# A change to a kernel

A Trainium2 kernel in raw Bass. Each change is traced through the code before it is run; then its result is given, and at the end why.

## The inputs

From the reference program:

~~~python
kernel_name = 'mk_xattn_ffn_d1_seqx_r2_393e41'
_drawn_inputs = setup_inputs
def setup_inputs(seed: int=0):
    np.random.seed(seed)
    _w = jnp.asarray
    def _rec_inputs():
        import jax
        import jax.numpy as jnp
        _rk = jax.random.key(seed)
        x = -0.0003929 + 0.9999 * jax.random.normal(jax.random.fold_in(_rk, 1), (32, 512, 512), jnp.float32)
        _lenS = 512 - jax.random.randint(jax.random.fold_in(_rk, 7), (32,), 0, max(1, 512 // 4) + 1, jnp.int32)
        _lenS2 = 512 - jax.random.randint(jax.random.fold_in(_rk, 8), (32,), 0, max(1, 512 // 4) + 1, jnp.int32)
        _ctx_1024P = jax.random.normal(jax.random.fold_in(_rk, 11), (32, 16, 512), jnp.float32)
        _ctx_1024c = jax.random.dirichlet(jax.random.fold_in(_rk, 511), 0.3 * jnp.ones((16,), jnp.float32), (32, 512))
        _ctx_1024t = jnp.einsum('bsk,bkd->bsd', _ctx_1024c, _ctx_1024P)
        _ctx_1024t = _ctx_1024t * jax.lax.rsqrt(jnp.mean(jnp.square(_ctx_1024t)) + 1e-12) * 0.953939
        ctx_1024 = -1.52775e-05 + 0.999936 * (_ctx_1024t + 0.3 * jax.random.normal(jax.random.fold_in(_rk, 611), (32, 512, 512), jnp.float32))
        return (x, ctx_1024)
    x, ctx_1024 = _rec_inputs()
    def _L0_xattn_setup():
        import jax, jax.numpy as jnp
        import numpy as np
        DIM = 512
        key = jax.random.key(seed)
        k1, k2, k3, k4 = jax.random.split(key, 4)
        decoder_states = jax.random.normal(k1, (32, 256, DIM), dtype=jnp.float32)
        encoder_states = jax.random.normal(k2, (32, 512, DIM), dtype=jnp.float32)
        bound = 1.0 / np.sqrt(2 * DIM)
        mlp_weight = jax.random.uniform(k3, (1, 2 * DIM), minval=-bound, maxval=bound, dtype=jnp.float32)
        mlp_bias = jax.random.uniform(k4, (1,), minval=-bound, maxval=bound, dtype=jnp.float32)
        return {'decoder_states': decoder_states, 'encoder_states': encoder_states, 'step': 0, 'mlp_weight': mlp_weight, 'mlp_bias': mlp_bias}
    _L0_xattn_all = _L0_xattn_setup()
    _L0_xattn_in = {k: v for k, v in _L0_xattn_all.items() if k in ('mlp_weight', 'mlp_bias')}
    del _L0_xattn_all
    def _L0_ffn_setup():
        import jax, jax.numpy as jnp
        import numpy as np
        B, S, H, E = (2, 4096, 512, 8)
        SCALE = 0.5
        key = jax.random.key(seed)
        k1, k2 = jax.random.split(key)
        x = jax.random.normal(k1, (B, S, H), dtype=jnp.float32)
        gate_w = jax.random.normal(k2, (E, H), dtype=jnp.float32) * 0.02
        coeff = SCALE * (1.0 + 0.05 * jnp.arange(E, dtype=jnp.float32))
        expert_w = coeff[:, None, None] * jnp.eye(H, dtype=jnp.float32)
        return {'x': x, 'gate_w': gate_w, 'expert_w': expert_w}
    _L0_ffn_all = _L0_ffn_setup()
    _L0_ffn_in = {k: v for k, v in _L0_ffn_all.items() if k in ('gate_w', 'expert_w')}
    del _L0_ffn_all
    return {'x': x, 'ctx_1024': ctx_1024, 'L0_xattn_mlp_weight': _L0_xattn_in['mlp_weight'], 'L0_xattn_mlp_bias': _L0_xattn_in['mlp_bias'], 'L0_ffn_gate_w': _L0_ffn_in['gate_w'], 'L0_ffn_expert_w': _L0_ffn_in['expert_w']}
def setup_inputs(seed=0):
    import zlib
    import numpy as np
    out = dict(_drawn_inputs(seed))
    spreads = {}
    factors = {}
    for name, (base, spread) in spreads.items():
        noise = np.random.default_rng([zlib.crc32(name.encode()), seed]).standard_normal(out[name].shape)
        drawn = base * np.exp(spread * noise) if base else spread * noise
        out[name] = jnp.asarray(drawn.astype(out[name].dtype))
    for name, factor in factors.items():
        out[name] = (out[name] * factor).astype(out[name].dtype)
    return out
~~~

## The kernel

This version passes the check below. Parts that the changes do not touch are left out, as marked.

~~~python
import concourse.bass as bass
from concourse import mybir
from contextlib import ExitStack
import numpy as np
FP32 = mybir.dt.float32
FP16 = mybir.dt.float16
BF16 = mybir.dt.bfloat16
I32 = mybir.dt.int32
U32 = mybir.dt.uint32
ALU = mybir.AluOpType
ACT = mybir.ActivationFunctionType
AX = mybir.AxisListType
P = 128
B, S, H, E = 32, 512, 512, 8
N = B * S
HC = H // P
TS = 8
STEP_TOKENS = TS * P
NS = N // STEP_TOKENS
NG = (N + E * (P - 1)) // P // TS + 1
QUEUE = N + P
DUMMY = E * QUEUE
ENTRIES = DUMMY + TS * P
# ... lines 24 to 28 left out
def constants():
# ... lines 30 to 49 left out
    at, cols, out = 0, {}, []
    for name, a in parts.items():
        a = np.broadcast_to(np.asarray(a, np.float32), (P, np.asarray(a).shape[1]))
        cols[name] = (at, at + a.shape[1])
        at += a.shape[1]
        out.append(a)
    return np.ascontiguousarray(np.concatenate(out, 1)), cols
ROUTE = ["scores_copied", "enc_copied", "stat_diff", "stat_sum", "enc_hi", "enc_rest", "enc_mid",
         "enc_parts", "enc_rows0", "enc_rows1", "stat_diff2", "var4", "scores", "best", "is_best",
# ... lines 59 to 65 stand in the diff
    x_rows = x.rearrange("b s h -> (b s) h")
    out_rows = out.rearrange("b s h -> (b s) h")
    queue = nc.dram_tensor("queue", [ENTRIES, 2], I32, kind="Internal").ap()
    with ExitStack() as stack:
        def sb(name, shape, dt):
            return stack.enter_context(nc.sbuf_tensor(name, shape, dt))
        def pb(name, shape, dt):
            return stack.enter_context(nc.psum_tensor(name, shape, dt))
        def sem(name):
            return stack.enter_context(nc.semaphore(name))
        cst = sb("cst", [P, const.shape[1]], FP32)
        def table(name):
            return cst[:, cols[name][0]:cols[name][1]]
# ... lines 79 to 82 left out
        w_hi = sb("w_hi", [P, E, HC * H], FP16)
        w_lo = sb("w_lo", [P, E, HC * H], FP16)
# ... lines 85 to 90 left out
        w_max = sb("w_max", [P, E], FP32)
# ... lines 92 to 94 left out
        w_scale = sb("w_scale", [P, E], I32)
        w_unscale = sb("w_unscale", [P, E], I32)
# ... lines 97 to 126 left out
        entry = sb("entry", [P, TS], U32)
# ... lines 128 to 132 left out
        done = sb("done", [P, E], FP32)
# ... lines 134 to 137 left out
        chosen = sb("chosen", [P, TS, E], FP32)
        start0 = sb("start0", [P, E], FP32)
        start1 = sb("start1", [P, E], FP32)
# ... lines 141 to 146 stand in the diff
        pick_scale = sb("pick_scale", [P, NG * TS], FP32)
        meta = sb("meta", [P, TS, 2], I32)
        batch_no = sb("batch_no", [P, TS], I32)
        oh = sb("oh", [P, TS // 2, P], BF16)
        ohT = sb("ohT", [P, TS, P], BF16)
        x_got = sb("x_got", [P, TS, H], FP32)
        x1 = sb("x1", [P, TS, H], FP32)
# ... lines 154 to 162 left out
        ids_mix = sb("ids_mix", [P, TS], U32)
        ids_out = sb("ids_out", [P, TS], U32)
        ln2 = sb("ln2", [P, 2, H], FP32)
        hiT = sb("hiT", [P, 2, HC * P], FP16)
# ... lines 167 to 172 stand in the diff
        ps_route = pb("ps_route", [P, 512], FP32)
        ps_bcast = pb("ps_bcast", [P, H], FP32)
        ps_lnT = pb("ps_lnT", [P, HC * P], FP32)
        ps_mm = pb("ps_mm", [P, 2, H], FP32)
# ... lines 177 to 182 left out
        small_in = sem("small_in")
        gate_in = sem("gate_in")
        queue_fill = sem("queue_fill")
        queue_filled = sem("queue_filled")
        tables_set = sem("tables_set")
        rows_clear = sem("rows_clear")
        gate_chain = sem("gate_chain")
        gate_T = sem("gate_T")
        w_in = [sem(f"w_in{k}") for k in range(2)]
        w_maxed = sem("w_maxed")
        w_allmax = sem("w_allmax")
        w_chain = sem("w_chain")
        w_T = sem("w_T")
        w_hi_set = sem("w_hi_set")
        w_lo_set = sem("w_lo_set")
        got_clear = sem("got_clear")
# ... lines 199 to 205 left out
        route = sem("route")
        enc_scored = sem("enc_scored")
        enc_rowed = sem("enc_rowed")
        ranked = sem("ranked")
        std1_set = sem("std1_set")
        queued = sem("queued")
# ... lines 212 to 217 stand in the diff
        batch_set = sem("batch_set")
        oh_set = sem("oh_set")
        oh_T = sem("oh_T")
        oh_T_copied = sem("oh_T_copied")
        enc_bcast = sem("enc_bcast")
        x1_set = sem("x1_set")
# ... lines 224 to 233 left out
        res_set = sem("res_set")
        stored = [sem(f"stored{k}") for k in range(4)]
        def route_at(s, name):
# ... lines 237 to 246 stand in the diff
            return not isinstance(k, int) or k > 0
        block = stack.enter_context(nc.Block())
        @block.sync
        def _(sp):
            sp.dma_start(cst[:, :], const).then_inc(const_in, 16)
            sp.wait_ge(rows_clear, 1)
            sp.dma_start(g_rows[0:E, :], gate_w).then_inc(gate_in, 16)
            sp.dma_start(g_rows[E:E + 1, :], mlp_weight[:, H:2 * H]).then_inc(gate_in, 16)
# ... lines 255 to 260 left out
            def alone(semaphore, value):
                sp.wait_ge(semaphore, value)
                sp.sem_inc(sp_waited, 1)
            def load_half(s, h):
                if later(s):
                    alone(x_T, tile_no(s - 1, 4 * h + 4))
                    alone(x_stats, tile_no(s - 1, 4 * h + 4))
                    alone(ctx_dotted, tile_no(s - 1, 4 * h + 4))
                src = 2 * s + h
                for dst, dram, arrived in ((x_in, x, x_loaded[h]), (c_in, ctx, c_loaded[h])):
# ... lines 271 to 304 stand in the diff
                step(t)
            for t in range(NS - 1, NG + 4):
                step(t)
            for k in range(4):
                sp.wait_ge(stored[k], 16 * (NG * TS // 4))
        @block.gpsimd
# ... lines 311 to 328 stand in the diff
                                        bounds_check=ENTRIES - 1, oob_is_err=False).then_inc(queued, 16)
            def gather(g, j):
                if later(g):
                    plain(tile_no(g - 1, j + 1), x1_set)
                plain(16 * (g + 1), meta_in[j])
                pool.indirect_dma_start(x_got[:, j, :], None, x_rows,
                                        bass.IndirectOffsetOnAxis(ap=meta[:, j, 0:1].bitcast(U32), axis=0),
                                        bounds_check=N - 1, oob_is_err=False).then_inc(got[j], 16)
            def scatter(g, j):
                plain(half_at(KEEP, g + 1, j // 4, "ids_out"), keep)
                plain(tile_no(g, j + 1), res_set)
# ... lines 340 to 359 stand in the diff
            with pool.Fori(5, NS) as t:
                step(t)
            for t in range(NS, NG + 4):
                step(t)
            scatter(NG - 1, 7)
# ... lines 365 to 376 stand in the diff
                    act.wait_ge(stats, half_at(STATS, g - 1, h, "rstd"))
                nc.scalar.activation(x1_std[:, 4 * h:4 * h + 4], x1_ss[:, 4 * h:4 * h + 4], ACT.Sqrt,
                                     bias=eps[:, :], scale=1.0 / H).then_inc(std2_set, 1)
            def std_x(s):
                act.wait_ge(route, route_at(s, "var4"))
                nc.scalar.activation(st_std[:, :], st_var4[:, :], ACT.Sqrt, bias=eps[:, :],
                                     scale=0.25).then_inc(std1_set, 1)
# ... lines 384 to 389 left out
            def square(g, j):
                n = tile_no(g, j)
                act.wait_ge(nmean_set, n + 1)
                if later(g):
                    act.wait_ge(std2_set, 2 * (g - 1) + j // 4 + 1)
                if j >= 1 or later(g):
                    act.wait_ge(squared, n)
                nc.scalar.activation(junk_a[:, :], x1[:, j, :], ACT.Square, bias=x1_nmean[:, j:j + 1],
                                     accum_out=x1_ss[:, j:j + 1]).then_inc(squared, 1)
            def high(g, j):
                n = tile_no(g, j)
                act.wait_ge(ln_T, n + 1)
                if j >= 2 or later(g):
                    act.wait_ge(multiplied, n - 1)
                nc.scalar.activation(hiT[:, j % 2, :], ps_lnT[:, :], ACT.Copy).then_inc(hi_set, 1)
            def make_base(g, j):
                n = tile_no(g, j)
                act.wait_ge(stats, half_at(STATS, g, j // 4, "base_bias"))
                if j >= 4 or later(g):
                    act.wait_ge(res_set, n - 3)
                nc.scalar.activation(base[:, j % 4, :], x1[:, j, :], ACT.Identity,
                                     bias=base_bias[:, j:j + 1], scale=base_scale[:, j:j + 1])\
                  .then_inc(base_set, 1)
            def normalise(g, j):
                n = tile_no(g, j)
                act.wait_ge(stats, half_at(STATS, g, j // 4, "base_bias"))
                if j >= 2 or later(g):
                    act.wait_ge(ln_T, n - 1)
                nc.scalar.activation(ln2[:, j % 2, :], x1[:, j, :], ACT.Identity,
                                     bias=ln_bias[:, j:j + 1], scale=ln_scale[:, j:j + 1])\
                  .then_inc(ln2_set, 1)
            def copy_ohT(g, h):
                act.wait_ge(oh_T, 2 * g + h + 1)
                if later(g):
                    act.wait_ge(enc_bcast, tile_no(g - 1, 4 * h + 4))
                nc.scalar.activation(ohT[:, 4 * h:4 * h + 4, :], ps_ohT[:, :, :], ACT.Copy)\
# ... lines 426 to 451 stand in the diff
                step(t)
            for t in range(NS, NG + 4):
                step(t)
        @block.tensor
        def _(pe):
            pe.wait_ge(const_in, 16)
            ident = table("ident")
            pe.wait_ge(gate_chain, 3)
# ... lines 460 to 478 stand in the diff
                if j >= 1 or later(g):
                    pe.wait_ge(lo_set, n)
                for c in range(HC):
                    last = nc.tensor.transpose(ps_lnT[:, c * P:(c + 1) * P],
                                               ln2[:, j % 2, c * P:(c + 1) * P], ident)
                last.then_inc(ln_T, 1)
            def spread_enc(g, j):
                n = tile_no(g, j)
                if j % 4 == 0:
# ... lines 488 to 495 stand in the diff
            def transpose_x(s, j):
                n = tile_no(s, j)
                if j % 4 == 0:
                    pe.wait_ge(x_loaded[j // 4], 16 * (s + 1))
                if j >= 1 or later(s):
                    pe.wait_ge(x_T_copied, n)
                for c in range(HC):
                    last = nc.tensor.transpose(ps_xT[:, c * P:(c + 1) * P],
                                               x_in[:, j, c * P:(c + 1) * P], ident)
                last.then_inc(x_T, 1)
            def score(s, j):
# ... lines 507 to 510 left out
                for c in range(HC):
                    last = nc.tensor.matmul(ps_sc[:, j, :], xT[:, j % 2, c * P:(c + 1) * P], gates[:, c, :],
                                            start=(c == 0), stop=(c == HC - 1))
                last.then_inc(scored, 1)
            def score_enc(s):
                pe.wait_ge(route, route_at(s, "enc_rows1"))
                for b in range(2):
                    for c in range(HC):
                        last = nc.tensor.matmul(ps_es[:, b, :],
                                                enc_now[:, 4 * b + c:4 * b + c + 1].to_broadcast([P, P]),
                                                gates[:, c, 0:E], start=(c == 0), stop=(c == HC - 1))
# ... lines 522 to 528 stand in the diff
                    for b in range(2):
                        last = nc.tensor.matmul(ps_enc[:, c * P:(c + 1) * P],
                                                enc_lhs[:, 4 * b + c, :, :].rearrange("p k b -> p (k b)"),
                                                ident_b[:, :], start=(b == 0), stop=(b == 1))
                last.then_inc(enc_rowed, 1)
            def rank_tokens(s):
                pe.wait_ge(route, route_at(s, "onehot"))
                for k in range(TS + 1):
                    last = nc.tensor.matmul(ps_rank.rearrange("p t e -> p (t e)"),
# ... lines 538 to 540 left out
                last.then_inc(ranked, 1)
            def transpose_onehot(g, h):
# ... lines 543 to 550 stand in the diff
            def multiply(g, j):
                n = tile_no(g, j)
                pe.wait_ge(hi_set, n + 1)
                pe.wait_ge(lo_set, n + 1)
                if j >= 2 or later(g):
                    pe.wait_ge(res_set, n - 1)
                if j == 0:
                    pe.wait_ge(pick, pick_at(g, "expert"))
                pe.wait_ge(tables_set, 1)
                e = pe.value_load(pick_expert[0:1, bass.ds(n, 1)], min_val=0, max_val=E - 1)
                k = 0
                for c in range(HC):
                    at = slice(c * H, (c + 1) * H)
                    xs = slice(c * P, (c + 1) * P)
                    for lhs, w in ((hiT, w_hi), (hiT, w_lo), (loT, w_hi)):
                        last = nc.tensor.matmul(ps_mm[:, j % 2, :], lhs[:, j % 2, xs],
                                                w[:, bass.ds(e, 1), at].rearrange("p a h -> p (a h)"),
                                                start=(k == 0), stop=(k == 3 * HC - 1))
                        k += 1
# ... lines 570 to 586 stand in the diff
                        enc_to_rows(t - 1)
                    if i == 3 and on(t - 1, NS):
# ... lines 589 to 594 stand in the diff
                step(t)
            with pe.Fori(5, NS) as t:
                step(t)
            for t in range(NS, NG + 4):
                step(t)
        @block.vector
        def _(dve):
            tt, ts, cp = nc.vector.tensor_tensor, nc.vector.tensor_scalar, nc.vector.tensor_copy
            stt, reduce = nc.vector.scalar_tensor_tensor, nc.vector.tensor_reduce
# ... lines 604 to 616 left out
            cp(next_ids[:, :], table("first_ids")).then_inc(tables_set, 1)
            dve.wait_ge(tables_set, 1)
            dve.wait_ge(gate_in, 32)
            reduce(g_sum[:, :], g_rows[:, :], AX.X, ALU.add).then_inc(gate_chain, 1)
            dve.wait_ge(gate_chain, 1)
            ts(g_sum[:, :], g_sum[:, :], -1.0 / H, None, ALU.mult).then_inc(gate_chain, 1)
            dve.wait_ge(gate_chain, 2)
            ts(g_rows[:, :], g_rows[:, :], g_sum[:, :], None, ALU.add).then_inc(gate_chain, 1)
# ... lines 625 to 635 stand in the diff
                    .then_inc(w_chain, 1)
                dve.wait_ge(w_chain, 6 * e + 1)
# ... lines 638 to 656 stand in the diff
                if gap == 0:
                    dve.wait_ge(scored, tile_no(s, TS))
                    cp(sc[:, :, :], ps_sc).then_inc(route, 1)
                    dve.wait_ge(ctx_dotted, tile_no(s, TS))
                    if later(s):
                        dve.wait_ge(enc_scored, s)
                    cp(enc_now[:, :], enc_col[:, :]).then_inc(route, 1)
                    dve.wait_ge(x_stats, tile_no(s, TS))
# ... lines 665 to 709 left out
            def route_slot2(s, gap):
# ... lines 711 to 717 left out
                if gap == 2:
# ... lines 719 to 721 left out
                    tt(onehot, key[:, :, :], best_key[:, :].unsqueeze(2).to_broadcast([P, TS, E]),
                       ALU.is_equal).then_inc(route, 1)
                if gap == 3:
                    dve.wait_ge(std1_set, s + 1)
                    nc.vector.reciprocal(st_rstd[:, :], st_std[:, :]).then_inc(route, 1)
                if gap == 4:
                    routed(s, "rstd")
# ... lines 729 to 736 stand in the diff
                    routed(s, "d_scaled")
                    if later(s):
                        dve.wait_ge(queued, 16 * TS * s)
                    ts(payload[:, :, 1].bitcast(FP32), st_d[:, :], bias[:, :], None, ALU.add).then_inc(route, 1)
                    cp(payload[:, :, 0], next_ids[:, :]).then_inc(route, 1)
# ... lines 742 to 757 left out
            def picked(g, name):
                dve.wait_ge(pick, pick_at(g, name))
            def spread(ap):
                return ap.unsqueeze(1).to_broadcast([P, TS, E])
# ... lines 762 to 794 left out
            def pick_slot5(g, gap):
                here = bass.ds(tile_no(g, 0), TS)
                if gap == 0:
                    picked(g, "start_terms")
                    reduce(start_f[:, :], start_t[:, :, :], AX.X, ALU.add).then_inc(pick, 1)
                    picked(g, "start_f")
                    tt(pick_entry[:, here], start_f[:, :], table("pick_entry"), ALU.add).then_inc(pick, 1)
                if gap == 1:
                    ts(pick_expert[:, here], expert_f[:, :], float(E - 1), None, ALU.min).then_inc(pick, 1)
                    reduce(taken[:, :], chosen[:, :, :].rearrange("p i e -> p e i"), AX.X, ALU.add)\
                        .then_inc(pick, 1)
# ... lines 806 to 816 stand in the diff
                at = slice(4 * h, 4 * h + 4)
                dve.wait_ge(std2_set, 2 * g + h + 1)
                nc.vector.reciprocal(x1_rstd[:, at], x1_std[:, at]).then_inc(stats, 1)
                if later(g):
                    dve.wait_ge(base_set, tile_no(g - 1, 4 * h + 4))
                    dve.wait_ge(ln2_set, tile_no(g - 1, 4 * h + 4))
                stats_done(g, h, "rstd")
                ts(ln_scale[:, at], x1_rstd[:, at], float(1 << LN_SHIFT), None, ALU.mult).then_inc(stats, 1)
                stt(ln_bias[:, at], x1_nmean[:, at], float(1 << LN_SHIFT), x1_rstd[:, at], ALU.mult, ALU.mult)\
# ... lines 826 to 832 stand in the diff
                        dve.wait_ge(stored[k], 16 * (2 * (g - 2) + h + 1))
# ... lines 834 to 844 stand in the diff
                at = slice(4 * h, 4 * h + 4)
                ts(batch_no[:, at], meta[:, at, 0], S.bit_length() - 1, None, ALU.logical_shift_right)\
                    .then_inc(batch_set, 1)
                dve.wait_ge(batch_set, 2 * g + h + 1)
                if h or later(g):
                    dve.wait_ge(oh_T, 2 * g + h)
                tt(oh[:, :, :], table("batch_of_col").unsqueeze(1).to_broadcast([P, 4, P]),
                   batch_no[:, at].unsqueeze(2).to_broadcast([P, 4, P]), ALU.is_equal).then_inc(oh_set, 1)
            def mix(g, j):
                n = tile_no(g, j)
                dve.wait_ge(enc_bcast, n + 1)
                dve.wait_ge(got[j], 16 * (g + 1))
                if later(g):
                    dve.wait_ge(base_set, tile_no(g - 1, j + 1))
                    dve.wait_ge(ln2_set, tile_no(g - 1, j + 1))
                    dve.wait_ge(squared, tile_no(g - 1, j + 1))
                stt(x1[:, j, :], x_got[:, j, :], meta[:, j, 1:2].bitcast(FP32), ps_bcast[:, :],
                    ALU.add, ALU.add, accum_out=x1_sum[:, j:j + 1]).then_inc(x1_set, 1)
            def negative_mean(g, j):
                dve.wait_ge(x1_set, tile_no(g, j) + 1)
                ts(x1_nmean[:, j:j + 1], x1_sum[:, j:j + 1], -1.0 / H, None, ALU.mult).then_inc(nmean_set, 1)
            def low(g, j):
                n = tile_no(g, j)
                dve.wait_ge(hi_set, n + 1)
                if j >= 2 or later(g):
                    dve.wait_ge(multiplied, n - 1)
                tt(loT[:, j % 2, :], ps_lnT[:, :], hiT[:, j % 2, :], ALU.subtract).then_inc(lo_set, 1)
            def finish(g, j):
                n = tile_no(g, j)
# ... lines 874 to 880 stand in the diff
                    ALU.mult, ALU.add).then_inc(res_set, 1)
            def dot_ctx(s, j):
                if j % 4 == 0:
                    dve.wait_ge(c_loaded[j // 4], 16 * (s + 1))
                if later(s):
                    dve.wait_ge(route, route_at(s - 1, "enc_copied"))
                stt(c_in[:, j, :], c_in[:, j, :], 1.0, w_enc[:, :], ALU.mult, ALU.mult,
                    accum_out=enc_col[:, j:j + 1]).then_inc(ctx_dotted, 1)
            def halves_stats(s, j):
                if j % 4 == 0:
                    dve.wait_ge(x_loaded[j // 4], 16 * (s + 1))
# ... lines 892 to 901 stand in the diff
                    if on(t - 2, NG):
                        if i == 4:
                            pick_slot4(t - 2, gap, isinstance(t, int) and t >= NS)
                        if i == 5:
# ... lines 906 to 934 stand in the diff
                step(t)
            for t in range(NS, NG + 4):
                step(t)
            finish(NG - 1, TS - 1)
# ... lines 939 to 955 left out
~~~

## The check

Each version is built for the chip and then run in the instruction-level simulator with its race detector on. The run must end, and the outputs must be finite and agree with the reference within bounds. A version can fail by a data race, a semaphore race, a deadlock, NaN or inf, wrong values, a read of memory that it has not written, or a refusal by the build. The simulator fills memory that was never written with NaN and refuses most reads of bytes that still belong to an earlier tile. The race detector takes semaphore waits and drains, with what follows from them, as order. Queue order serves between TensorE's matmuls and transposes, except in the row-tile case below; on another engine it does not order a compute instruction's write after an earlier compute instruction's read, whatever the distance. It also counts as data races, when nothing orders them, two engines on one PSUM bank and 32-partition quadrant, reads included; two matmuls from different row tiles of one tiling mode into one bank and quadrant; and two Pool instructions in which different Q7 cores both read or both write the same 16 partitions, the cores being counted from each operand's start partition. A wait on an engine's compute instruction covers its earlier compute instructions. Most reads of SBUF or PSUM bytes last written under another tensor's name are refused, padding included.

## Change 1, to the kernel above

~~~diff
--- before.py
+++ after.py
@@ -59,7 +59,8 @@
          "key", "best_key", "onehot", "rstd", "d_scaled", "enc_table", "payload_d", "payload",
          "next_ids", "rank", "rank_own", "counts", "entry_f", "entry"]
 PICK = ["full_i", "full", "avail", "prefix_terms", "prefix", "passed", "start0", "expert_f", "start1",
-        "chosen", "start_terms", "start_f", "entry", "expert", "taken", "done", "scale_terms", "scale"]
+        "chosen", "start_terms", "start_f", "entry", "expert", "taken", "done"]
+SCALE = ["is_expert", "scale_terms", "scale"]
 STATS = ["rstd", "ln_scale", "ln_bias", "base_scale", "base_bias"]
 KEEP = ["ids_out", "ids_mix"]
 def build(nc, x, ctx, mlp_weight, mlp_bias, gate_w, expert_w, const, cols, out):
@@ -141,6 +142,7 @@
         start_t = sb("start_t", [P, TS, E], FP32)
         start_f = sb("start_f", [P, TS], FP32)
         taken = sb("taken", [P, E], FP32)
+        is_expert = sb("is_expert", [P, TS, E], FP32)
         scale_t = sb("scale_t", [P, TS, E], FP32)
         pick_entry = sb("pick_entry", [P, NG * TS], I32)
         pick_expert = sb("pick_expert", [P, NG * TS], I32)
@@ -167,6 +169,7 @@
         loT = sb("loT", [P, 2, HC * P], FP16)
         base = sb("base", [P, 4, H], FP32)
         res = sb("res", [P, 4, H], FP32)
+        w_stage = (base, res)
         ps_xT = pb("ps_xT", [P, HC * P], FP32)
         ps_scores = pb("ps_scores", [P, 512], FP32)
         ps_rows = pb("ps_rows", [P, 512], FP32)
@@ -212,6 +215,7 @@
         pool_waited = sem("pool_waited")
         sp_waited = sem("sp_waited")
         pick = sem("pick")
+        scale = sem("scale")
         meta_in = [sem(f"meta_in{j}") for j in range(TS)]
         got = [sem(f"got{j}") for j in range(TS)]
         keep = sem("keep")
@@ -237,10 +241,20 @@
             return s * len(ROUTE) + (ROUTE.index(name) + 1)
         def pick_at(g, name):
             return g * len(PICK) + (PICK.index(name) + 1)
+        def scale_at(g, name):
+            return g * len(SCALE) + (SCALE.index(name) + 1)
         def half_at(chain, g, h, name):
             return (2 * g + h) * len(chain) + (chain.index(name) + 1)
         def tile_no(g, j):
             return g * TS + j
+        def mixed(t, i):
+            return t - 3 + (i - 2) // TS, (i - 2) % TS
+        def ahead(t, i, k):
+            return t - 4 + (i + k) // TS, (i + k) % TS
+        def prepared(t, i):
+            if isinstance(t, int) and t < E // 2 and i >= 4:
+                return [(2 * t + (i - 4) // 2, 2 * (i % 2) + k) for k in range(2)]
+            return []
         def on(k, count):
             return not isinstance(k, int) or 0 <= k < count
         def later(k):
@@ -271,34 +285,41 @@
                     sp.dma_start(dst[:, 4 * h:4 * h + 4, :],
                                  dram[bass.ds(src, 1), :, :].rearrange("a (j p) h -> p (a j) h", p=P))\
                       .then_inc(arrived, 16)
+            def load_weights(e):
+                if e >= 2:
+                    alone(w_lo_set, HC * (e - 1))
+                sp.dma_start(w_stage[e % 2][:, :, :], expert_w[e].rearrange("(c p) h -> p c h", p=P))\
+                  .then_inc(w_in[e % 2], 16)
+            def read_meta(g, j):
+                if later(g):
+                    alone(x1_set, tile_no(g - 1, j + 1))
+                    alone(keep, half_at(KEEP, g - 1, j // 4, "ids_mix"))
+                    alone(batch_set, 2 * (g - 1) + j // 4 + 1)
+                    alone(got[j], 16 * g)
+                at = sp.value_load(pick_entry[0:1, bass.ds(tile_no(g, j), 1)], min_val=0, max_val=ENTRIES - P)
+                sp.dma_start(meta[:, j, :], queue[bass.ds(at, P), :]).then_inc(meta_in[j], 16)
             for h in range(2):
                 load_half(0, h)
-            for e in range(E):
-                if e >= 2:
-                    alone(w_lo_set, HC * (e - 1))
-                if e == 1:
-                    alone(queue_filled, 16)
-                stage = (x_got, x1)[e % 2]
-                sp.dma_start(stage[:, 0:HC, :], expert_w[e].rearrange("(c p) h -> p c h", p=P))\
-                  .then_inc(w_in[e % 2], 16)
+                load_weights(h)
             def step(t):
                 s, g = t, t - 2
                 if on(s + 1, NS):
                     load_half(s + 1, 0)
+                if isinstance(t, int) and 2 * t + 2 < E:
+                    load_weights(2 * t + 2)
                 if on(g, NG):
                     alone(pick, pick_at(g, "entry"))
                     routed = g + 1 if not isinstance(g, int) else min(g + 1, NS - 1)
                     alone(queued, 16 * TS * (routed + 1))
-                    for j in range(TS):
-                        if later(g):
-                            alone(x1_set, tile_no(g - 1, j + 1))
-                            alone(keep, half_at(KEEP, g - 1, j // 4, "ids_mix"))
-                            alone(got[j], 16 * g)
-                        at = sp.value_load(pick_entry[0:1, bass.ds(tile_no(g, j), 1)],
-                                           min_val=0, max_val=ENTRIES - P)
-                        sp.dma_start(meta[:, j, :], queue[bass.ds(at, P), :]).then_inc(meta_in[j], 16)
+                    for j in range(6):
+                        read_meta(g, j)
                 if on(s + 1, NS):
                     load_half(s + 1, 1)
+                if isinstance(t, int) and 2 * t + 3 < E:
+                    load_weights(2 * t + 3)
+                if on(g, NG):
+                    for j in range(6, TS):
+                        read_meta(g, j)
             for t in range(5):
                 step(t)
             with sp.Fori(5, NS - 1) as t:
@@ -311,18 +332,18 @@
         def _(pool):
             nc.gpsimd.memset(x1[:, :, :].rearrange("p t h -> p (t h)").bitcast(I32)[:, 0:2 * ENTRIES // P],
                              NO_TOKEN).then_inc(queue_fill, 1)
-            for e in range(E):
+            nc.gpsimd.memset(x_got[:, :, :], 0.0).then_inc(got_clear, 1)
+            pool.wait_ge(got_clear, 1)
+            def widest(e):
                 pool.wait_ge(w_maxed, e + 1)
                 nc.gpsimd.partition_all_reduce(w_amax[:, e:e + 1], w_max[:, e:e + 1], P,
                                                bass.bass_isa.ReduceOp.absmax).then_inc(w_allmax, 1)
-            pool.wait_ge(w_lo_set, HC * (E - 1))
-            nc.gpsimd.memset(x_got[:, :, :], 0.0).then_inc(got_clear, 1)
-            pool.wait_ge(got_clear, 1)
-            pool.wait_ge(queue_filled, 16)
             def plain(value, semaphore):
                 pool.wait_ge(semaphore, value)
                 pool.sem_inc(pool_waited, 1)
             def enqueue(s, j):
+                if isinstance(s, int) and s == 0 and j == 0:
+                    pool.wait_ge(queue_filled, 16)
                 plain(route_at(s, "entry"), route)
                 pool.indirect_dma_start(queue, bass.IndirectOffsetOnAxis(ap=entry[:, j:j + 1], axis=0),
                                         payload[:, j, :], None,
@@ -340,20 +361,21 @@
                 pool.indirect_dma_start(out_rows, bass.IndirectOffsetOnAxis(ap=ids_out[:, j:j + 1], axis=0),
                                         res[:, j % 4, :], None,
                                         bounds_check=N - 1, oob_is_err=False).then_inc(stored[j % 4], 16)
-            gathers = {5: (0, 1, 2), 6: (3, 4), 7: (5, 6)}
+            gathers = {7: (0, 1, 2), 8: (3, 4), 9: (5,), 10: (6,), 11: (7,)}
             def step(t):
                 for i in range(TS):
-                    if i == 0 and on(t - 3, NG):
-                        gather(t - 3, 7)
-                    if i == 0 and on(t - 5, NG):
-                        scatter(t - 5, 7)
-                    if i > 0 and on(t - 4, NG):
-                        scatter(t - 4, i - 1)
-                    if i == 4 and on(t - 1, NS):
-                        for j in range(TS):
+                    for j in gathers.get(i + TS, ()):
+                        if on(t - 3, NG):
+                            gather(t - 3, j)
+                    if on(ahead(t, i, -1)[0], NG):
+                        scatter(*ahead(t, i, -1))
+                    if isinstance(t, int) and t < E // 2 and i in (2, 4):
+                        widest(2 * t + (i - 2) // 2)
+                    if i in (4, 5) and on(t - 1, NS):
+                        for j in range(4 * (i - 4), 4 * (i - 4) + 4):
                             enqueue(t - 1, j)
-                    if on(t - 2, NG):
-                        for j in gathers.get(i, ()):
+                    for j in gathers.get(i, ()):
+                        if on(t - 2, NG):
                             gather(t - 2, j)
             for t in range(5):
                 step(t)
@@ -365,12 +387,11 @@
         @block.scalar
         def _(act):
             act.wait_ge(tables_set, 1)
-            for e in range(E):
-                for c in range(HC):
-                    act.wait_ge(w_T, HC * e + c + 1)
-                    act.wait_ge(w_chain, 6 * (e + 1))
-                    nc.scalar.activation(w_hi[:, e, c * H:(c + 1) * H], ps_mm[:, c % 2, :], ACT.Copy,
-                                         scale=w_scale[:, e:e + 1].bitcast(FP32)).then_inc(w_hi_set, 1)
+            def split_high(e, c):
+                act.wait_ge(w_T, HC * e + c + 1)
+                act.wait_ge(w_chain, 6 * (e + 1))
+                nc.scalar.activation(w_hi[:, e, c * H:(c + 1) * H], ps_mm[:, c % 2, :], ACT.Copy,
+                                     scale=w_scale[:, e:e + 1].bitcast(FP32)).then_inc(w_hi_set, 1)
             def std_x1(g, h):
                 act.wait_ge(squared, tile_no(g, 4 * h + 4))
                 if later(g):
@@ -426,26 +447,26 @@
                   .then_inc(oh_T_copied, 1)
             def step(t):
                 for i in range(TS):
-                    if i == 0 and on(t - 4, NG):
+                    if i == 2 and on(t - 4, NG):
                         std_x1(t - 4, 1)
-                    if i == 4 and on(t - 3, NG):
+                    if i == 6 and on(t - 3, NG):
                         std_x1(t - 3, 0)
-                    if on(t - 4 + (i + 1) // TS, NG):
-                        high(t - 4 + (i + 1) // TS, (i + 1) % TS)
+                    if on(ahead(t, i, 1)[0], NG):
+                        high(*ahead(t, i, 1))
                     if on(t, NS):
                         copy_xT(t, i)
-                    if i == 1 and on(t - 3, NG):
-                        copy_ohT(t - 3, 1)
-                    if i == 7 and on(t - 2, NG):
-                        copy_ohT(t - 2, 0)
+                    if i in (1, 4) and on(t - 3, NG):
+                        copy_ohT(t - 3, i // 4)
                     if i == 2 and on(t - 1, NS):
                         std_x(t - 1)
-                    if on(t - 4 + (i + 1) // TS, NG):
-                        make_base(t - 4 + (i + 1) // TS, (i + 1) % TS)
-                    if on(t - 4 + (i + 2) // TS, NG):
-                        normalise(t - 4 + (i + 2) // TS, (i + 2) % TS)
-                    if on(t - 3, NG):
-                        square(t - 3, i)
+                    if on(ahead(t, i, 1)[0], NG):
+                        make_base(*ahead(t, i, 1))
+                    if on(ahead(t, i, 2)[0], NG):
+                        normalise(*ahead(t, i, 2))
+                    if on(mixed(t, i)[0], NG):
+                        square(*mixed(t, i))
+                    for e, c in prepared(t, i):
+                        split_high(e, c)
             for t in range(5):
                 step(t)
             with act.Fori(5, NS) as t:
@@ -460,19 +481,16 @@
             for c in range(HC):
                 last = nc.tensor.transpose(ps_lnT[:, c * P:(c + 1) * P], g_rows[:, c * P:(c + 1) * P], ident)
             last.then_inc(gate_T, 1)
-            for e in range(E):
-                stage = (x_got, x1)[e % 2]
+            pe.wait_ge(gate_chain, 4)
+            def transpose_weights(e, c):
+                n = HC * e + c
                 pe.wait_ge(w_in[e % 2], 16 * (e // 2 + 1))
-                for c in range(HC):
-                    n = HC * e + c
-                    if n >= 2:
-                        pe.wait_ge(w_lo_set, n - 1)
-                    for f in range(HC):
-                        last = nc.tensor.transpose(ps_mm[:, c % 2, f * P:(f + 1) * P],
-                                                   stage[:, f, c * P:(c + 1) * P], ident)
-                    last.then_inc(w_T, 1)
-            pe.wait_ge(gate_chain, 4)
-            pe.wait_ge(tables_set, 1)
+                if n >= 2:
+                    pe.wait_ge(w_lo_set, n - 1)
+                for f in range(HC):
+                    last = nc.tensor.transpose(ps_mm[:, c % 2, f * P:(f + 1) * P],
+                                               w_stage[e % 2][:, f, c * P:(c + 1) * P], ident)
+                last.then_inc(w_T, 1)
             def transpose_ln(g, j):
                 n = tile_no(g, j)
                 pe.wait_ge(ln2_set, n + 1)
@@ -488,8 +506,8 @@
                     pe.wait_ge(oh_T_copied, 2 * g + j // 4 + 1)
                 if j >= 1 or later(g):
                     pe.wait_ge(x1_set, n)
-                if j in (0, 3):
-                    rows = g + 1 + j // 3
+                if j in (0, 1):
+                    rows = g + 1 + j
                     pe.wait_ge(route, route_at(min(rows, NS - 1) if isinstance(g, int) else rows, "enc_table"))
                 nc.tensor.matmul(ps_bcast[:, :], ohT[:, j, :], enc_tab[:, :], start=True, stop=True)\
                   .then_inc(enc_bcast, 1)
@@ -522,7 +540,7 @@
                 last.then_inc(enc_scored, 1)
             def enc_to_rows(s):
                 if on(s - 2, NG):
-                    pe.wait_ge(oh_T_copied, 2 * (s - 2) + 2)
+                    pe.wait_ge(oh_T_copied, 2 * (s - 2) + 1)
                 if later(s):
                     pe.wait_ge(route, route_at(s - 1, "enc_table"))
                 for c in range(HC):
@@ -543,8 +561,8 @@
                 pe.wait_ge(oh_set, 2 * g + h + 1)
                 if h or later(g):
                     pe.wait_ge(oh_T_copied, 2 * g + h)
-                if h == 0 and on(g + 1, NS):
-                    pe.wait_ge(route, route_at(g + 1, "enc_table"))
+                if h == 1 and on(g + 2, NS):
+                    pe.wait_ge(route, route_at(g + 2, "enc_table"))
                 for k in range(4):
                     last = nc.tensor.transpose(ps_ohT[:, k, :], oh[:, k, :], ident_b[:, :])
                 last.then_inc(oh_T, 1)
@@ -570,17 +588,14 @@
                 last.then_inc(multiplied, 1)
             def step(t):
                 for i in range(TS):
-                    g, j = t - 4 + (i + 1) // TS, (i + 1) % TS
-                    if on(g, NG):
-                        transpose_ln(g, j)
-                    if on(t - 3, NG):
-                        spread_enc(t - 3, i)
+                    if on(ahead(t, i, 1)[0], NG):
+                        transpose_ln(*ahead(t, i, 1))
+                    if on(mixed(t, i)[0], NG):
+                        spread_enc(*mixed(t, i))
                     if on(t, NS):
                         transpose_x(t, i)
-                    if i == 1 and on(t - 3, NG):
-                        transpose_onehot(t - 3, 1)
-                    if i == 7 and on(t - 2, NG):
-                        transpose_onehot(t - 2, 0)
+                    if i in (1, 4) and on(t - 3, NG):
+                        transpose_onehot(t - 3, i // 4)
                     if i == 1 and on(t - 1, NS):
                         score_enc(t - 1)
                     if i == 2 and on(t - 1, NS):
@@ -589,6 +604,8 @@
                         rank_tokens(t - 1)
                     if on(t - 4, NG):
                         multiply(t - 4, i)
+                    for e, c in prepared(t, i):
+                        transpose_weights(e, c)
                     if on(t, NS):
                         score(t, i)
             for t in range(5):
@@ -625,11 +642,11 @@
             dve.wait_ge(gate_T, 1)
             cp(gates[:, :, :], ps_lnT[:, :].rearrange("p (c k) -> p c k", c=HC)[:, :, 0:E + 1])\
                 .then_inc(gate_chain, 1)
-            for e in range(E):
-                stage = (x_got, x1)[e % 2]
+            dve.wait_ge(small_in, 32)
+            def weights_scale(e):
                 col = slice(e, e + 1)
                 dve.wait_ge(w_in[e % 2], 16 * (e // 2 + 1))
-                reduce(w_max[:, col], stage[:, 0:HC, :], AX.XY, ALU.max, apply_absolute_value=True)\
+                reduce(w_max[:, col], w_stage[e % 2][:, :, :], AX.XY, ALU.max, apply_absolute_value=True)\
                     .then_inc(w_maxed, 1)
                 dve.wait_ge(w_allmax, e + 1)
                 ts(w_exp[:, col], w_amax[:, col].bitcast(I32), 23, None, ALU.logical_shift_right)\
@@ -638,19 +655,18 @@
                 ts(w_exp[:, col], w_exp[:, col], W_TOP + LN_SHIFT + 1, None, ALU.max).then_inc(w_chain, 1)
                 dve.wait_ge(w_chain, 6 * e + 2)
                 ts(w_exp2[:, col], w_exp[:, col], -1.0, W_TOP + 254.0, ALU.mult, ALU.add).then_inc(w_chain, 1)
+                dve.wait_ge(w_chain, 6 * e + 3)
                 ts(w_exp[:, col], w_exp[:, col], float(W_TOP + LN_SHIFT), None, ALU.subtract)\
                     .then_inc(w_chain, 1)
                 dve.wait_ge(w_chain, 6 * e + 4)
                 ts(w_scale[:, col], w_exp2[:, col], 23, None, ALU.logical_shift_left).then_inc(w_chain, 1)
                 ts(w_unscale[:, col], w_exp[:, col], 23, None, ALU.logical_shift_left).then_inc(w_chain, 1)
-                dve.wait_ge(w_chain, 6 * e + 6)
-                for c in range(HC):
-                    at = slice(c * H, (c + 1) * H)
-                    dve.wait_ge(w_hi_set, HC * e + c + 1)
-                    stt(w_lo[:, e, at], ps_mm[:, c % 2, :], w_scale[:, col].bitcast(FP32), w_hi[:, e, at],
-                        ALU.mult, ALU.subtract).then_inc(w_lo_set, 1)
-            dve.wait_ge(got_clear, 1)
-            dve.wait_ge(small_in, 32)
+            def split_low(e, c):
+                at = slice(c * H, (c + 1) * H)
+                dve.wait_ge(w_chain, 6 * (e + 1))
+                dve.wait_ge(w_hi_set, HC * e + c + 1)
+                stt(w_lo[:, e, at], ps_mm[:, c % 2, :], w_scale[:, e:e + 1].bitcast(FP32), w_hi[:, e, at],
+                    ALU.mult, ALU.subtract).then_inc(w_lo_set, 1)
             def routed(s, *names):
                 dve.wait_ge(route, max(route_at(0, name) for name in names) + s * len(ROUTE))
             def route_slot0(s, gap):
@@ -729,8 +745,8 @@
                     tt(st_d[:, :], sc[:, :, E], st_rstd[:, :], ALU.mult).then_inc(route, 1)
                 if gap == 5:
                     dve.wait_ge(enc_rowed, s + 1)
-                    if on(s - 2, NG) and later(s - 1):
-                        dve.wait_ge(enc_bcast, tile_no(s - 2, 3))
+                    if on(s - 2, NG):
+                        dve.wait_ge(enc_bcast, tile_no(s - 2, 1))
                     tt(enc_tab[:, :], enc_tab[:, :], ps_enc[:, :], ALU.add).then_inc(route, 1)
             def route_slot3(s, gap):
                 if gap == 0:
@@ -806,11 +822,23 @@
                 if gap == 2:
                     picked(g, "taken")
                     tt(done[:, :], done[:, :], taken[:, :], ALU.add).then_inc(pick, 1)
-                    tt(scale_t[:, :, :], chosen[:, :, :], spread(w_unscale[:, :].bitcast(FP32)), ALU.mult)\
-                        .then_inc(pick, 1)
+            def scale_slot7(g, gap):
+                here = bass.ds(tile_no(g, 0), TS)
+                if gap == 1:
+                    if later(g):
+                        dve.wait_ge(scale, scale_at(g - 1, "scale_terms"))
+                    tt(is_expert[:, :, :], spread(table("expert")),
+                       pick_expert[:, here].unsqueeze(2).to_broadcast([P, TS, E]), ALU.is_equal)\
+                        .then_inc(scale, 1)
+                if gap == 2:
+                    dve.wait_ge(scale, scale_at(g, "is_expert"))
+                    if isinstance(g, int) and g == 0:
+                        dve.wait_ge(w_chain, 6 * E)
+                    tt(scale_t[:, :, :], is_expert[:, :, :], spread(w_unscale[:, :].bitcast(FP32)), ALU.mult)\
+                        .then_inc(scale, 1)
                 if gap == 3:
-                    picked(g, "scale_terms")
-                    reduce(pick_scale[:, here], scale_t[:, :, :], AX.X, ALU.add).then_inc(pick, 1)
+                    dve.wait_ge(scale, scale_at(g, "scale_terms"))
+                    reduce(pick_scale[:, here], scale_t[:, :, :], AX.X, ALU.add).then_inc(scale, 1)
             def stats_done(g, h, name):
                 dve.wait_ge(stats, half_at(STATS, g, h, name))
             def x1_stats(g, h):
@@ -826,7 +854,7 @@
                     .then_inc(stats, 1)
                 ts(base_scale[:, at], x1_rstd[:, at], 1.0, None, ALU.add).then_inc(stats, 1)
                 tt(base_bias[:, at], x1_nmean[:, at], x1_rstd[:, at], ALU.mult).then_inc(stats, 1)
-            def keep_ids(g, h):
+            def keep_for_scatter(g, h):
                 at = slice(4 * h, 4 * h + 4)
                 if on(g - 2, NG):
                     for k in range(4):
@@ -834,11 +862,12 @@
                 if later(g):
                     dve.wait_ge(keep, half_at(KEEP, g - 1, h, "ids_mix"))
                 cp(ids_out[:, at], ids_mix[:, at]).then_inc(keep, 1 if on(g, NG) else 2)
-                if on(g, NG):
-                    for k in range(4):
-                        dve.wait_ge(meta_in[4 * h + k], 16 * (g + 1))
-                    dve.wait_ge(keep, half_at(KEEP, g, h, "ids_out"))
-                    cp(ids_mix[:, at], meta[:, at, 0].bitcast(U32)).then_inc(keep, 1)
+            def keep_from_meta(g, h):
+                at = slice(4 * h, 4 * h + 4)
+                for k in range(4):
+                    dve.wait_ge(meta_in[4 * h + k], 16 * (g + 1))
+                dve.wait_ge(keep, half_at(KEEP, g, h, "ids_out"))
+                cp(ids_mix[:, at], meta[:, at, 0].bitcast(U32)).then_inc(keep, 1)
             def onehot_batches(g, h):
                 for k in range(4):
                     dve.wait_ge(meta_in[4 * h + k], 16 * (g + 1))
@@ -874,7 +903,7 @@
                 dve.wait_ge(multiplied, n + 1)
                 dve.wait_ge(base_set, n + 1)
                 if j == 0:
-                    dve.wait_ge(pick, pick_at(g, "scale"))
+                    dve.wait_ge(scale, scale_at(g, "scale"))
                 if j >= 4 or later(g):
                     dve.wait_ge(stored[j % 4], 16 * (2 * g + j // 4))
                 stt(res[:, j % 4, :], ps_mm[:, j % 2, :], pick_scale[:, bass.ds(n, 1)], base[:, j % 4, :],
@@ -892,10 +921,12 @@
                 nc.vector.bn_stats(bn[:, j, :], x_in[:, j, :]).then_inc(x_stats, 1)
             def step(t):
                 def between(i, gap):
-                    if gap == 0 and i == 0 and on(t - 4, NG):
+                    if gap == 1 and i == 2 and on(t - 4, NG):
                         x1_stats(t - 4, 1)
-                    if gap == 0 and i == 5 and on(t - 3, NG):
+                    if gap == 1 and i == 6 and on(t - 3, NG):
                         x1_stats(t - 3, 0)
+                    if i == 7 and on(t - 3, NG):
+                        scale_slot7(t - 3, gap)
                     if on(t - 1, NS):
                         if i < 4:
                             (route_slot0, route_slot1, route_slot2, route_slot3)[i](t - 1, gap)
@@ -906,29 +937,32 @@
                             pick_slot5(t - 2, gap)
                 for i in range(TS):
                     if i in (0, 4) and on(t - 3, NG + 1):
-                        keep_ids(t - 3, i // 4)
-                    if i == 1 and on(t - 3, NG):
-                        onehot_batches(t - 3, 1)
-                    if i == 7 and on(t - 2, NG):
-                        onehot_batches(t - 2, 0)
+                        keep_for_scatter(t - 3, i // 4)
+                    if i in (1, 4) and on(t - 3, NG):
+                        keep_from_meta(t - 3, i // 4)
+                        onehot_batches(t - 3, i // 4)
+                    if isinstance(t, int) and t < E // 2 and i in (2, 4):
+                        weights_scale(2 * t + (i - 2) // 2)
                     between(i, 0)
-                    if on(t - 4 + (i - 1) // TS, NG):
-                        finish(t - 4 + (i - 1) // TS, (i - 1) % TS)
+                    if on(ahead(t, i, -1)[0], NG):
+                        finish(*ahead(t, i, -1))
                     between(i, 1)
-                    if on(t - 3, NG):
-                        mix(t - 3, i)
+                    if on(mixed(t, i)[0], NG):
+                        mix(*mixed(t, i))
                     between(i, 2)
                     if on(t, NS):
                         dot_ctx(t, i)
                     between(i, 3)
-                    if on(t - 3, NG):
-                        negative_mean(t - 3, i)
-                    if on(t - 4 + (i + 1) // TS, NG):
-                        low(t - 4 + (i + 1) // TS, (i + 1) % TS)
+                    if on(mixed(t, i)[0], NG):
+                        negative_mean(*mixed(t, i))
+                    if on(ahead(t, i, 1)[0], NG):
+                        low(*ahead(t, i, 1))
                     between(i, 4)
                     if on(t, NS):
                         halves_stats(t, i)
                     between(i, 5)
+                    for e, c in prepared(t, i):
+                        split_low(e, c)
             for t in range(5):
                 step(t)
             with dve.Fori(5, NS) as t:
~~~

### Trace

1. The diff in order.
- PICK loses its two scale names. New chain SCALE, buffer `is_expert`, semaphore `scale`.
- `w_stage = (base, res)` replaces `x_got`/`x1` as weight staging.
- Helpers `mixed`, `ahead`, `prepared`, `scale_at`.
- SP: weight loads spread over steps 0-2; `read_meta` split 6+2, with an added `batch_set` wait.
- Pool: `x_got` memset moved to the front, `widest(e)` inside steps, later gathers, `queue_filled` waited in the first enqueue.
- ACT/PE/DVE: weight preparation becomes `split_high`, `transpose_weights`, `weights_scale`, `split_low` at steps 0-3. It uses `ps_mm` banks, `w_hi`, `w_lo`, `w_T`, `w_hi_set`, `w_lo_set`.
- Mixing moves two slots later; the `enc_tab` and one-hot waits are shifted; `keep_ids` is split; the scale is computed in slot 7.

2. Schedule of preparation. `prepared(t, i)` gives at t=0, i=4: (0,0),(0,1); i=5: (0,2),(0,3); i=6,7: expert 1. At t=3, i=4,5 give expert 6, and i=6,7 give (7,0),(7,1) and (7,2),(7,3). `weights_scale(2t)` runs at i=2 and `weights_scale(2t+1)` at i=4, each before its splits. Pool issues `widest` in the same slots, ahead of `enqueue` at i=4. SP in step 0 issues `load_weights(2)` after `w_lo_set` 4, which `split_low(0,3)` reaches at t=0, i=5, and expert 2 is needed at t=1, i=2. In step 2, `load_weights(7)` waits for 24, reached at t=2, i=7, and the gathers of that slot need only meta 0-2, read before it. No cycle.

3. Staging buffers. Is `base` overwritten early? `make_base(0,0)` comes at t=3, i=7 and writes `base[:,0]`, last staged for expert 6. ACT passed `w_T` 28 and `w_chain` 42 in `split_high(6,3)` at i=5, so PE's and DVE's reads are finished. `res` is first written by `finish(0,0)` at t=4, i=1, after DVE passed `w_hi_set` 32, which follows `w_T` 32. Both close.

4. `x1` and `x_got`. The filler in `x1` feeds the queue fill. `mix(0,0)` waits `got[0]`, whose gather follows Pool's `pool.wait_ge(queue_filled, 16)`. The `x_got` memset is waited for through `got_clear` before any gather. Closed. The DMA that performs the fill is in lines left out.

5. `enc_tab`. For g=0, step 3: `spread_enc(0,0)` at i=2 needs table 1, and `route_slot2` gap 5 for s=2 waits `enc_bcast` 1, so table 2 comes after that read. `spread_enc(0,1)` at i=3 waits for table 2. `transpose_onehot(0,1)` at i=4 waits for table 2 before `ps_ohT` is rewritten. A middle trip t=10, g=7, s=9 gives `enc_bcast` 57, that is `spread_enc(7,0)`, in the same slot. Closes.

6. Meta and mixing. `read_meta(g,6)` waits `x1_set` 8(g-1)+7, produced by DVE at step g+3, i=0; its gather is Pool's at step g+3, i=2. The inputs for DVE's step were requested earlier by SP, so nothing circles. `x1_stats(t-4,1)` at i=2 follows `mix(t-4,7)` at i=1. Closed.

7. Scale chain. `is_expert` compares `table("expert")` with `pick_expert`; the table's definition is in left-out lines. `finish(0,0)` at t=4 waits `scale` 3, from t=3, i=7. `w_chain` 48 precedes it. Closed on what is printed.

8. `ps_mm` handover from preparation to the real matmuls. Formerly PE finished all weight transposes before any step, with four whole steps ahead of the first `multiply`. Now `transpose_weights(7,2)` and `(7,3)` are issued at t=3, i=7, and `multiply(0,0)` at t=4, i=0. Banks: `c % 2` gives bank 0 for (7,2) and bank 1 for (7,3); `multiply(0,0)` writes `ps_mm[:, 0, :]`, bank 0. Does PE wait for `split_low(7,2)`, that is `w_lo_set` 31?

9. PE's waits in that stretch. `transpose_weights(7,3)`, n=31, waits `w_lo_set` 30, meaning `split_low(7,1)`. Then `score(3,7)` is issued, whose waits are in lines left out. At t=4, i=0:
- `transpose_ln(0,1)`: `ln2_set` 2 and `lo_set` 1.
- `spread_enc(0,6)`, since `mixed(4,0)` = (0,6): `x1_set` 6, and no `oh_T_copied` wait beyond `copy_ohT(0,1)` from i=4.
- `transpose_x(4,0)`: `x_loaded[0]` 80 and `x_T_copied` 32.
- `multiply(0,0)`: `hi_set` 1, `lo_set` 1, `pick` for "expert" (step 2), `tables_set` 1. The `res_set` wait is skipped, because j=0 and g=0.

10. Where those producers stand. On DVE at t=3, i=7 the order is `mix(0,5)` (x1_set 6), `dot_ctx`, `negative_mean`, `low(0,0)` (lo_set 1), `halves_stats(3,7)`, and only then `split_low(7,2)`, `split_low(7,3)`. On ACT at t=3, i=7 the order is `high(0,0)`, `copy_xT(3,7)`, `make_base(0,0)`, `normalise(0,1)` (ln2_set 2), `square(0,5)`, and then `split_high(7,2)`, `split_high(7,3)`. Every value PE waits for is produced before the two splits. A wait on an engine's compute instruction covers its earlier compute instructions, not later ones.

11. Could another path carry the order? `x_loaded[0]` 80 comes from SP's `load_half(4,0)`, which waits for tiles up to (3,4), produced at i=3; SP's last `w_lo_set` wait is 24. `score(3,7)` naturally concerns `copy_xT(3,7)`, again ahead of the splits; its exact lines are not shown. `tables_set` has its value long before. No printed wait on 31 or 32 exists on PE.

12. Effect. The split reads of bank 0, `split_high(7,2)` on ACT and `split_low(7,2)` on DVE, are unordered with PE's first matmul into bank 0. The Trainium skill's PSUM page says TensorE writing a bank and quadrant while ScalarE or VectorE reads it raises a collision, with no arbitration. The same hole stands for `multiply(0,1)` at i=1 against bank 1 and the (7,3) splits: that `multiply` waits `hi_set` 2 and `lo_set` 2, and `low(0,1)` at t=4, i=0 comes after `split_low(7,3)`, so bank 1 is ordered. Only bank 0 is exposed. Queue order on PE orders its own transposes before its matmul, which does not help the readers.

13. Reach by timing. Everything `multiply(0,0)` waits for can be ready when PE arrives; only `score(3,7)`, `transpose_ln(0,1)`, `spread_enc` and `transpose_x(4,0)` lie between, while ACT and DVE still have a copy and a two-input operation pending. The missing order does not depend on this.

14. Weighing. Deadlock, staging and encoder-table suspicions closed on printed lines. The one fault is the handover of `ps_mm` bank 0: `multiply(0,0)` has no wait reaching `split_low(7,2)` or `split_high(7,2)`. Forecast: a data race, reported around the change from step 3 to step 4; wrong values would be secondary. The remaining doubt is the hidden waits of `score`.

Verdict before the run: it fails with a data race (chance of passing: 10 in 100).

### Result

The version failed with a data race.

~~~text
PsumBankConflict: PSUM bank conflict (core 0): PE WRITE(ps_mm) and the earlier Activation READ(ps_mm) both use PSUM bank 6, partitions 0-31, and nothing orders them: the earlier instruction is Activation instruction #79 and engine PE is only synchronized with Activation instructions through #77.
Prior Instruction I-3008 : ACT Activation wait:S[w_chain]>=48 out=[dt.float16@w_hi_set+15360:[[16384, 128], [1, 512]]] in=[dt.float32@ps_mm_set:[[1024, 128], [1, 512]], 0, dt.float32@w_scale_set+7:[[8, 128], [1, 1]], 0] func=ActivationFunctionType.Copy  update:S[w_hi_set]++1
Current Instruction I-4619 :  PE Matmult out=[dt.float32@ps_mm_set:[[1024, 128], [1, 512]]] in=[dt.float16@w_hi_set:R[PE_tmp_4617][[16384, 128], [1, 512]], dt.float16@hiT_set:[[1024, 128], [1, 128]]] start_tensor_calc=True stop_tensor_calc=False tile_size=(128, 128) tile_position=(0, 0) 
~~~

## Trying a fix

Step 12 found this: the Activation read is `split_high(7, 2)`, since offset 15360 is 7·2048 + 1024, and the PE write into bank 6 is `multiply(0, 0)`. PE needs `w_lo_set` 32, which covers both split engines and the finished weight tables.

~~~diff
--- before.py
+++ after.py
@@ -575,4 +575,6 @@
                 if j == 0:
                     pe.wait_ge(pick, pick_at(g, "expert"))
+                    if isinstance(g, int) and g == 0:
+                        pe.wait_ge(w_lo_set, HC * E)
                 pe.wait_ge(tables_set, 1)
                 e = pe.value_load(pick_expert[0:1, bass.ds(n, 1)], min_val=0, max_val=E - 1)
~~~

`split_low(7, 3)` raises `w_lo_set` to 32 after waiting for `w_hi_set` 32, so the wait orders `multiply(0, 0)` after every split read of `ps_mm` and every write of `w_hi` and `w_lo`. Both splits need only PE work of step 3, so no cycle appears. PE keeps this order in later trips. The main risk is a second fault in the steady trips, which the stop at step 4 hid. Chance of passing: 85 in 100.

The patched version passed the check.

The run bears out the cause: the bank conflict is gone, and no second fault shows in the later trips. The patched version was not run on a chip. The patch cures the fault. Count 31 would guard bank 0; 32 also covers the last writes of `w_hi` and `w_lo`, which `multiply(0, 0)` may read. It holds that first `multiply`, and PE's instructions queued after it, until the last splits are done; the rest of the change stays.

## Why change 1 failed

The deciding rule is the check's: two engines on one PSUM bank and quadrant need an order, reads included. In the passing kernel all preparation preceded the steps on ACT and DVE, so `hi_set` 1 and `lo_set` 1 covered the split reads.

The Trainium skill's PSUM page adds that colliding reads mostly get wrong data. By the code, an early matmul would also overwrite transposed weights before they are read.

The trace in hindsight. The forecast of a data race was right. Steps 8 to 10 decided it, step 10 by listing the order on DVE and ACT. Step 11 is false in "tiles up to (3,4)": `load_half(4, 0)` waits for count 28, so the last tile is (3,3), done at i=3. Step 12's "The same hole stands for `multiply(0,1)`" is false, as its own sentence then shows through `lo_set` 2. Step 14's "The one fault is the handover" is too narrow: the writes of `w_hi` and `w_lo` in the splits (7,2) and (7,3) were also unordered with the reads of those parts by the later matmuls of the same `multiply`, should the register-held `e` be 7. The wait in the patched version covers them too. The failing result settles the doubt over `score`'s left-out waits: none reached the ACT read. Steps 4 and 7 rested partly on left-out lines.

To carry over. When a setup phase is interleaved into the main loop and shares PSUM banks or tables with it, check that each main-phase access to them, not just the first, is ordered after every setup access that conflicts with it, by waits and drains and what follows from them, or by queue order between TensorE's matmuls and transposes (the row-tile case apart); the instructions whose counts used to cover setup by program order may now be issued before it.
